# Loading the score stacks piece by piece, as each bf16 part of q and k becomes ready

A Trainium2 kernel in raw Bass, reviewed for correctness before it was run.

## The reference

~~~python
import numpy as np
import jax
import jax.numpy as jnp
def _softmax(x, axis=-1):
    return jax.nn.softmax(x, axis=axis)
def _gelu(x):
    return jax.nn.gelu(x, approximate=True)
def _silu(x):
    return jax.nn.silu(x)
def _sigmoid(x):
    return jax.nn.sigmoid(x)
def _layernorm(x, axis=-1, eps=1e-05):
    m = jnp.mean(x, axis=axis, keepdims=True)
    v = jnp.var(x, axis=axis, keepdims=True)
    return (x - m) / jnp.sqrt(v + eps)
def _scatter_add(tgt, idx, src, axis=0):
    return tgt.at[idx].add(src)
def _segment_sum(src, seg, n):
    return jax.ops.segment_sum(src, seg, n)
kernel_name = 'mk_decoder_preln_d1_seqx_r8_a776a7'
def setup_inputs(seed: int=0):
    np.random.seed(seed)
    _w = jnp.asarray
    def _rec_inputs():
        import jax
        import jax.numpy as jnp
        _rk = jax.random.key(seed)
        x = -0.0005207 + 1.001 * jax.random.normal(jax.random.fold_in(_rk, 1), (32, 128, 128), jnp.float32)
        _lenS = 128 - jax.random.randint(jax.random.fold_in(_rk, 7), (32,), 0, max(1, 128 // 4) + 1, jnp.int32)
        _lenS2 = 128 - jax.random.randint(jax.random.fold_in(_rk, 8), (32,), 0, max(1, 128 // 4) + 1, jnp.int32)
        _ctx_1024P = jax.random.normal(jax.random.fold_in(_rk, 11), (32, 16, 128), jnp.float32)
        _ctx_1024c = jax.random.dirichlet(jax.random.fold_in(_rk, 511), 0.3 * jnp.ones((16,), jnp.float32), (32, 128))
        _ctx_1024t = jnp.einsum('bsk,bkd->bsd', _ctx_1024c, _ctx_1024P)
        _ctx_1024t = _ctx_1024t * jax.lax.rsqrt(jnp.mean(jnp.square(_ctx_1024t)) + 1e-12) * 0.953939
        ctx_1024 = -0.000514642 + 1.00011 * (_ctx_1024t + 0.3 * jax.random.normal(jax.random.fold_in(_rk, 611), (32, 128, 128), jnp.float32))
        return (x, ctx_1024)
    x, ctx_1024 = _rec_inputs()
    def _L0_attn_setup():
        import jax, jax.numpy as jnp
        import numpy as np
        EPS = 1e-05
        WINDOW = 32
        N_HEADS = 16
        key = jax.random.key(seed)
        k1, k2, k3 = jax.random.split(key, 3)
        B, S, D = (2, 256, 128)
        x = jax.random.normal(k1, (B, S, D), dtype=jnp.float32)
        gamma = jnp.ones((D,), dtype=jnp.float32)
        beta = jnp.zeros((D,), dtype=jnp.float32)
        W_qkv = jax.random.normal(k2, (3 * D, D), dtype=jnp.float32) * (1.0 / np.sqrt(D))
        W_out = jax.random.normal(k3, (D, D), dtype=jnp.float32) * (1.0 / np.sqrt(D))
        return {'x': x, 'gamma': gamma, 'beta': beta, 'W_qkv': W_qkv, 'W_out': W_out}
    _L0_attn_all = _L0_attn_setup()
    _L0_attn_in = {k: v for k, v in _L0_attn_all.items() if k in ('gamma', 'beta', 'W_qkv', 'W_out')}
    del _L0_attn_all
    def _L0_xattn_setup():
        import jax, jax.numpy as jnp
        import numpy as np
        HEADS = 16
        LOCAL_ATTN_CTX = 128
        NEG = -1000000000.0
        def _split_heads(x, h):
            B, N, D = x.shape
            return x.reshape(B, N, h, D // h).transpose(0, 2, 1, 3)
        def _local_mask(n, ctx):
            idx = jnp.arange(n)
            return (jnp.abs(idx[:, None] - idx[None, :]) <= ctx).astype(jnp.float32)
        key = jax.random.key(seed)
        kq, kk, kv = jax.random.split(key, 3)
        B, N, D = (1, 256, 128)
        q = jax.random.normal(kq, (B, N, D), dtype=jnp.float32)
        k = jax.random.normal(kk, (B, N, D), dtype=jnp.float32)
        v = jax.random.normal(kv, (B, N, D), dtype=jnp.float32)
        return {'q': q, 'k': k, 'v': v}
    _L0_xattn_all = _L0_xattn_setup()
    _L0_xattn_in = {k: v for k, v in _L0_xattn_all.items() if k in ()}
    del _L0_xattn_all
    def _L0_ffn_setup():
        import jax, jax.numpy as jnp
        import numpy as np
        EPS = 1e-05
        def act_quant(x):
            scale = 127.0 / jnp.clip(jnp.max(jnp.abs(x), axis=-1, keepdims=True), EPS, None)
            q = jnp.clip(jnp.round(x * scale), -128.0, 127.0) / scale
            return x + jax.lax.stop_gradient(q - x)
        def weight_quant(w):
            scale = 1.0 / jnp.clip(jnp.mean(jnp.abs(w)), EPS, None)
            q = jnp.clip(jnp.round(w * scale), -1.0, 1.0) / scale
            return w + jax.lax.stop_gradient(q - w)
        def bitlinear(x, w):
            return act_quant(x) @ weight_quant(w).T
        key = jax.random.key(seed)
        k1, k2, k3, k4 = jax.random.split(key, 4)
        H, I = (128, 512)
        B, S = (4, 512)
        init = 0.02
        x = jax.random.normal(k1, (B, S, H), dtype=jnp.float32)
        w_gate = jax.random.normal(k2, (I, H), dtype=jnp.float32) * init
        w_up = jax.random.normal(k3, (I, H), dtype=jnp.float32) * init
        w_down = jax.random.normal(k4, (H, I), dtype=jnp.float32) * init
        return {'x': x, 'w_gate': w_gate, 'w_up': w_up, 'w_down': w_down}
    _L0_ffn_all = _L0_ffn_setup()
    _L0_ffn_in = {k: v for k, v in _L0_ffn_all.items() if k in ('w_gate', 'w_up', 'w_down')}
    del _L0_ffn_all
    return {'x': x, 'ctx_1024': ctx_1024, 'L0_attn_gamma': _L0_attn_in['gamma'], 'L0_attn_beta': _L0_attn_in['beta'], 'L0_attn_W_qkv': _L0_attn_in['W_qkv'], 'L0_attn_W_out': _L0_attn_in['W_out'], 'L0_ffn_w_gate': _L0_ffn_in['w_gate'], 'L0_ffn_w_up': _L0_ffn_in['w_up'], 'L0_ffn_w_down': _L0_ffn_in['w_down']}
def reference(x, ctx_1024, L0_attn_gamma, L0_attn_beta, L0_attn_W_qkv, L0_attn_W_out, L0_ffn_w_gate, L0_ffn_w_up, L0_ffn_w_down):
    import jax
    import jax.numpy as jnp
    def _L0_attn_ref(x, gamma, beta, W_qkv, W_out):
        import jax, jax.numpy as jnp
        import numpy as np
        EPS = 1e-05
        WINDOW = 32
        N_HEADS = 16
        B, S, D = x.shape
        H = N_HEADS
        hd = D // H
        scale = 1.0 / np.sqrt(hd)
        residual = x
        mu = jnp.mean(x, axis=-1, keepdims=True)
        var = jnp.var(x, axis=-1, keepdims=True)
        xn = (x - mu) * jax.lax.rsqrt(var + EPS) * gamma + beta
        qkv = jnp.einsum('bsd,ed->bse', xn, W_qkv)
        qkv = qkv.reshape(B, S, 3, H, hd)
        q, k, v = (qkv[:, :, 0], qkv[:, :, 1], qkv[:, :, 2])
        scores = jnp.einsum('bqhd,bkhd->bhqk', q, k) * scale
        row = jnp.arange(S)[:, None]
        col = jnp.arange(S)[None, :]
        mask = (col <= row) & (col >= row - WINDOW)
        scores = jnp.where(mask[None, None], scores, -jnp.inf)
        attn = jax.nn.softmax(scores, axis=-1)
        out = jnp.einsum('bhqk,bkhd->bqhd', attn, v).reshape(B, S, D)
        out = jnp.einsum('bsd,ed->bse', out, W_out)
        return out + residual
    def _L0_xattn_ref(q, k, v):
        import jax, jax.numpy as jnp
        import numpy as np
        HEADS = 16
        LOCAL_ATTN_CTX = 128
        NEG = -1000000000.0
        def _split_heads(x, h):
            B, N, D = x.shape
            return x.reshape(B, N, h, D // h).transpose(0, 2, 1, 3)
        def _local_mask(n, ctx):
            idx = jnp.arange(n)
            return (jnp.abs(idx[:, None] - idx[None, :]) <= ctx).astype(jnp.float32)
        B, N, D = q.shape
        qh = _split_heads(q, HEADS)
        kh = _split_heads(k, HEADS)
        vh = _split_heads(v, HEADS)
        dh = D // HEADS
        scale = 1.0 / np.sqrt(dh).astype(np.float32)
        mask = _local_mask(N, LOCAL_ATTN_CTX)
        w = jnp.einsum('bhnd,bhmd->bhnm', qh, kh) * scale
        w = w * mask + NEG * (1.0 - mask)
        w = jax.nn.softmax(w, axis=-1)
        a = jnp.einsum('bhnm,bhmd->bhnd', w, vh)
        return a.transpose(0, 2, 1, 3).reshape(B, N, D)
    def _L0_ffn_ref(x, w_gate, w_up, w_down):
        import jax, jax.numpy as jnp
        import numpy as np
        EPS = 1e-05
        def act_quant(x):
            scale = 127.0 / jnp.clip(jnp.max(jnp.abs(x), axis=-1, keepdims=True), EPS, None)
            q = jnp.clip(jnp.round(x * scale), -128.0, 127.0) / scale
            return x + jax.lax.stop_gradient(q - x)
        def weight_quant(w):
            scale = 1.0 / jnp.clip(jnp.mean(jnp.abs(w)), EPS, None)
            q = jnp.clip(jnp.round(w * scale), -1.0, 1.0) / scale
            return w + jax.lax.stop_gradient(q - w)
        def bitlinear(x, w):
            return act_quant(x) @ weight_quant(w).T
        g = bitlinear(x, w_gate)
        u = bitlinear(x, w_up)
        h = jnp.square(jax.nn.relu(g)) * u
        return bitlinear(h, w_down)
    x = x + _L0_attn_ref(_layernorm(x, axis=-1), L0_attn_gamma, L0_attn_beta, L0_attn_W_qkv, L0_attn_W_out)
    x = x + _L0_xattn_ref(_layernorm(x, axis=-1), ctx_1024, ctx_1024)
    x = x + _L0_ffn_ref(_layernorm(x, axis=-1), L0_ffn_w_gate, L0_ffn_w_up, L0_ffn_w_down)
    return x
_drawn_inputs = setup_inputs
def setup_inputs(seed=0):
    import zlib
    import numpy as np
    out = dict(_drawn_inputs(seed))
    spreads = {'L0_attn_gamma': (1.0, 0.2), 'L0_attn_beta': (0.0, 0.1)}
    factors = {'L0_ffn_w_gate': 8.0, 'L0_ffn_w_up': 8.0, 'L0_ffn_w_down': 8.0}
    for name, (base, spread) in spreads.items():
        noise = np.random.default_rng([zlib.crc32(name.encode()), seed]).standard_normal(out[name].shape)
        drawn = base * np.exp(spread * noise) if base else spread * noise
        out[name] = jnp.asarray(drawn.astype(out[name].dtype))
    for name, factor in factors.items():
        out[name] = (out[name] * factor).astype(out[name].dtype)
    return out
~~~

## The kernel before

This version passed the check below.

Parts that the change does not touch are left out, as marked.

~~~python
import struct
from contextlib import ExitStack
import concourse.bass as bass
from concourse import mybir
F32 = mybir.dt.float32
BF16 = mybir.dt.bfloat16
ALU = mybir.AluOpType
ACT = mybir.ActivationFunctionType
AX = mybir.AxisListType
B, S, D = 32, 128, 128
H = 16
HD = D // H
FF = 512
FC = FF // 128
WINDOW = 32
EPS = 1e-5
SCALE = float(HD) ** -0.5
MASKED = -1e30
ROUND = 1.5 * 2.0**23
T = 2
NG = B // T
NT = T * S
HPC = 4
CH = H // HPC
CPG = T * CH
PARTS = 3
DATA_ROWS = 6 * HD
MAX_ROW = DATA_ROWS
ROWS = 64
RING = 4
SLOT_Q = [(0, 0), (1, 0), (2, 0), (3, 1), (4, 1), (5, 2)]
SLOT_K = [(0, 0), (1, 1), (2, 2), (3, 0), (4, 1), (5, 0)]
ONE_PAIR = struct.unpack("f", struct.pack("I", 0x3F803F80))[0]
LOADS = len(SLOT_K) + len(SLOT_Q)
FIRST_HALF = {
    0: ([("zT", 0, -1)], [("sP", 0, 1), ("sbase", 0, 0)]),
    1: ([("cmT", 1, 3), ("sadd", 0, 1), ("cmax", 1, 3)], [("qk", 0, -1), ("sOT", 1, 1)]),
    2: ([("snorm", 1, 1), ("v", 0, -1)], [("split", 0, -1), ("xqT", 0, 4)]),
    3: ([("sOn", 1, 1)], [("gu", 0, 4)]),
    4: ([("sP", 1, 1)], [("smT", 0, 0), ("fmul", 0, 4), ("sadd", 1, 1), ("smax", 0, 0), ("xload", 0, -2)]),
    5: ([], [("hq", 0, 4), ("xstats", 0, 1)]),
    6: ([("gu", 1, 4), ("cOT", 0, 3)], [("hT", 0, 4), ("cout", 0, 3)]),
    7: ([("fmul", 1, 4)], [("dn", 0, 4), ("hq", 1, 4)])}
SECOND_HALF = {
    0: ([("y", 0, 4)], [("smT", 1, 0), ("smax", 1, 0), ("hT", 1, 4)]),
    1: ([("xctx", 0, 1)], [("qT", 0, 1), ("dn", 1, 4)]),
    2: ([("cOT", 1, 3)], [("y", 1, 4), ("xsplit", 0, 1), ("cout", 1, 3), ("sstats", 0, -2)]),
    3: ([("fstats", 0, 3)], [("xkeep", 0, 1)]),
    4: ([], [("cmT", 0, 2), ("cmax", 0, 2)]),
# ... lines 50 to 52 left out
def order():
    steps = []
    for half, first, second, v, lags in ((FIRST_HALF, "s1", "c2", "cpv", (0, 3)),
                                         (SECOND_HALF, "c1", "s2", "spv", (2, 0))):
        for i in range(CPG):
            steps.append((first, i, lags[0]))
            steps += half[i][0]
            steps.append((second, i, lags[1]))
            steps += half[i][1]
            if i:
                steps.append((v, i - 1, lags[1]))
        steps.append((v, CPG - 1, lags[1]))
    return steps
STEPS = order()
LAGS = [lag for _, _, lag in STEPS]
FIRST, LAST = min(LAGS), NG - 1 + max(LAGS)
LOOP_FROM = max(LAGS) + 2
LOOP_TO = LOOP_FROM + (NG - 1 + min(LAGS) - LOOP_FROM + 1) // 2 * 2
USES = {"zT": ["a"], "qk": ["a"], "v": ["c"], "smT": ["b"], "cmT": ["b"], "sOT": ["b"], "sOn": ["b"], "sP": ["c"],
        "cOT": ["b"], "qT": ["a"], "xqT": ["a"], "gu": ["a", "c"], "hT": ["a"], "dn": ["c"]}
def fills(step, i):
    if step in ("s1", "c1"):
        return [(f"p1{i % 2}", step)]
    if step in ("s2", "c2"):
        return [(f"p2{i % 2}", step), ("ring", step)]
    if step in ("spv", "cpv"):
# ... lines 79 to 93 left out
TABLE, PER_BODY = ordinals()
class Group:
    def __init__(self, v, ref):
        self.v, self.ref, self.b = v, ref, ref % 2
    def nth(self, bank, key, i):
        return (self.v - self.ref) * PER_BODY[bank] + TABLE[bank, key, i, self.ref]
def wait(eng, sem, value):
    if not isinstance(value, int) or value > 0:
        eng.wait_ge(sem, value)
def run_bodies(eng, step_of):
    def body(n, ref):
        for step, i, lag in STEPS:
            if 0 <= ref - lag < NG and step in step_of:
                step_of[step](Group(n - lag, ref - lag), i)
    for n in range(FIRST, LOOP_FROM):
        body(n, n)
# ... lines 110 to 115 left out
def build(nc, x, ctx_k, ctx_t, gamma, beta, w_qk, w_v, w_o, w_gate, w_up, w_down, out):
    with ExitStack() as stack:
        def sb(name, shape, dt=F32):
            return stack.enter_context(nc.sbuf_tensor(name, shape, dt))
        def sem(name):
            return stack.enter_context(nc.semaphore(name))
        bank = {n: stack.enter_context(nc.psum_tensor(f"bank_{n}", [128, 512], F32))
                for n in ("p10", "p11", "p20", "p21", "pv", "a", "b", "c")}
        filled = {n: sem(f"filled_{n}") for n in bank if n != "pv"}
        taken = {n: sem(f"taken_{n}") for n in bank}
# ... lines 126 to 154 left out
        s_rest = sb("s_rest", [128, 2, 2, NT])
        s_parts = sb("s_parts", [128, 2, 2, PARTS, NT], BF16)
        s_v = sb("s_v", [128, 2, T, H, 32])
        s_q = sb("s_q", [ROWS, 2, H, NT], BF16)
        s_k = sb("s_k", [ROWS, 2, H, NT], BF16)
        s_neg = sb("s_neg", [128, 2, T, H], BF16)
        s_row = sb("s_row", [H, 2, T, S], BF16)
# ... lines 162 to 164 left out
        s_o = sb("s_o", [128, T, D])
        s_onT = sb("s_onT", [128, T, S])
        x1 = sb("x1", [128, 2, T, D])
        x1c = sb("x1c", [128, 2, T, D])
        c_bn = sb("c_bn", [128, 2, T, 6])
        c_mv = sb("c_mv", [128, 2, T, 2])
        c_small = sb("c_small", [128, 2, 3, T])
        c_qn = sb("c_qn", [128, 2, T, D])
        c_kT = sb("c_kT", [128, 2, NT])
        c_kn = sb("c_kn", [128, 2, T, D])
        c_rest = sb("c_rest", [128, 2, 2, NT])
        c_parts = sb("c_parts", [128, 2, 2, PARTS, NT], BF16)
        c_v = sb("c_v", [128, 2, T, H, 32])
        c_q = sb("c_q", [ROWS, 2, H, NT], BF16)
        c_k = sb("c_k", [ROWS, 2, H, NT], BF16)
        c_neg = sb("c_neg", [128, 2, T, H], BF16)
        c_row = sb("c_row", [H, 2, T, S], BF16)
        c_oT = sb("c_oT", [128, T, 512])
        c_rs = sb("c_rs", [128, T, H])
        c_o = sb("c_o", [128, T, D])
        x2 = sb("x2", [128, 2, T, D])
        f_bn = sb("f_bn", [128, 2, T, 6])
        f_mv = sb("f_mv", [128, 2, T, 2])
        f_small = sb("f_small", [128, 2, 12, T])
        f_max = sb("f_max", [128, 2, T])
        f_inv = sb("f_inv", [128, 2, T])
        xc = sb("xc", [128, 2, T, D])
        xr = sb("xr", [128, 2, T, D])
        xq = sb("xq", [128, 2, T, D], BF16)
        xqT = sb("xqT", [128, 2, NT], BF16)
        relu = sb("relu", [128, T, FF])
        relu2 = sb("relu2", [128, T, FF])
        hid = sb("hid", [128, T, FF])
        hr = sb("hr", [128, T, FF])
        hq = sb("hq", [128, T, FF], BF16)
        hT = sb("hT", [128, T, FC, 128], BF16)
        h_small = sb("h_small", [128, T, 5])
        y_out = sb("y_out", [128, 2, T, D])
        consts_in = sem("consts_in")
        pool_set = sem("pool_set")
        stacks_set = sem("stacks_set")
        weights = sem("weights")
        weight_sums = sem("weight_sums")
        x_loaded = sem("x_loaded")
        s_stats = sem("s_stats")
        s_scales = sem("s_scales")
        s_lo = sem("s_lo")
        s_based = sem("s_based")
        s_hi = sem("s_hi")
        s_stacked = sem("s_stacked")
        s_mrow = sem("s_mrow")
        s_norm = sem("s_norm")
        c_loaded = sem("c_loaded")
        c_stats = sem("c_stats")
        c_scales = sem("c_scales")
        c_ctx = sem("c_ctx")
        c_kept = sem("c_kept")
        c_hi = sem("c_hi")
        c_lo = sem("c_lo")
        c_stacked = sem("c_stacked")
        c_mrow = sem("c_mrow")
        c_norm = sem("c_norm")
        f_stats = sem("f_stats")
        f_scales = sem("f_scales")
        f_maxed = sem("f_maxed")
        f_square = sem("f_square")
        f_hidden = sem("f_hidden")
        f_quant = sem("f_quant")
        written = sem("written")
        attn = {"s": (s_q, s_k, s_v, s_neg, s_row, s_oT), "c": (c_q, c_k, c_v, c_neg, c_row, c_oT)}
        stacked = {"s": s_stacked, "c": c_stacked}
        mrow = {"s": s_mrow, "c": c_mrow}
        POOL_SET, WEIGHT_STEPS = 15, 15
        def wait_alone(eng, sem_, value):
            if not isinstance(value, int):
                value = eng.to_reg(value)
                eng.wait_ge(pool_set, 1)
            wait(eng, sem_, value)
        x_v = x.rearrange("(g t) s d -> g s t d", t=T)
        out_v = out.rearrange("(g t) s d -> g s t d", t=T)
        ctx_k_v = ctx_k.rearrange("(g t) s d -> g s t d", t=T)
        ctx_t_v = ctx_t.rearrange("p (g n) -> g p n", n=NT)
        block = stack.enter_context(nc.Block())
        N_SSTATS, N_SSCALES, N_SLO = 2 * T, 8 + 2 * T, 2
        N_CSTATS, N_CSCALES, N_CCTX, N_CLO = 2 * T, 3 + T, 4 + T, 2
        N_FSTATS, N_FSCALES, N_FMAX = 2 * T, 13 + 2 * T, 2
        N_HID, N_NORM = 6, 2 * T
        @block.sync
        def _(sp):
            for dst, src in ((wqk[:], w_qk), (wv[:], w_v), (wo[:], w_o), (wraw[:, 0, :], w_gate),
                             (wraw[:, 1, :], w_up), (wraw[:, 2, :], w_down), (gam[:], gamma), (bet[:], beta)):
                sp.dma_start(dst, src).then_inc(consts_in, 16)
            def load_stacks(g, parts, q_stack, k_stack, sem_):
                for side, st, slots in ((0, q_stack, SLOT_Q), (1, k_stack, SLOT_K)):
                    rows = st[:].rearrange("p b h n -> p b (h n)")
                    for slot, part in slots:
                        sp.dma_start(rows[slot * HD:(slot + 1) * HD, g.b, :], parts[:, g.b, side, part, :])\
                            .then_inc(sem_, 16)
            def xload(g, i):
                wait_alone(sp, s_based, g.v - 1)
                wait_alone(sp, x_loaded, 16 * g.v)
                sp.dma_start(x_in[:, g.b, :, :], x_v[g.v]).then_inc(x_loaded, 16)
            def split(g, i):
                wait_alone(sp, s_lo, N_SLO * (g.v + 1))
                if g.ref >= 2:
                    before = Group(g.v - 2, g.ref - 2)
                    wait_alone(sp, filled["p20"], before.nth("p20", "s2", CPG - 2) + 1)
                    wait_alone(sp, filled["p21"], before.nth("p21", "s2", CPG - 1) + 1)
                load_stacks(g, s_parts, s_q, s_k, s_stacked)
            def ctx_load(g, i):
                if g.ref >= 2:
                    wait_alone(sp, c_ctx, N_CCTX * (g.v - 1))
                sp.dma_start(c_kT[:, g.b, :], ctx_t_v[g.v]).then_inc(c_loaded, 16)
                sp.dma_start(c_kn[:, g.b, :, :], ctx_k_v[g.v]).then_inc(c_loaded, 16)
            def xsplit(g, i):
                wait_alone(sp, c_lo, N_CLO * (g.v + 1))
                wait_alone(sp, c_ctx, N_CCTX * (g.v + 1))
                if g.ref >= 2:
                    before = Group(g.v - 2, g.ref - 2)
                    wait_alone(sp, filled["p20"], before.nth("p20", "c2", CPG - 2) + 1)
                    wait_alone(sp, filled["p21"], before.nth("p21", "c2", CPG - 1) + 1)
                load_stacks(g, c_parts, c_q, c_k, c_stacked)
            def max_rows(a, key):
                q_stack, row = attn[a][0], attn[a][4]
                def step(g, t):
                    wait_alone(sp, taken["b"], g.nth("b", key, t) + 1)
                    sp.dma_start(q_stack[MAX_ROW:MAX_ROW + 1, g.b, :, t * S:(t + 1) * S],
                                 row[:, g.b, t, :]).then_inc(mrow[a], 16)
                return step
            def y_store(g, t):
                if t == T - 1:
                    wait_alone(sp, taken["c"], g.nth("c", "dn", t) + 1)
                    sp.dma_start(out_v[g.v], y_out[:, g.b, :, :]).then_inc(written, 16)
            sp.wait_ge(stacks_set, 2)
            sp.wait_ge(pool_set, POOL_SET)
            run_bodies(sp, {"xload": xload, "split": split, "xstats": ctx_load, "xsplit": xsplit, "y": y_store,
                            "smax": max_rows("s", "smT"),
                            "cmax": max_rows("c", "cmT")})
            sp.wait_ge(written, 16 * NG)
        @block.gpsimd
        def _(pool):
            nc.gpsimd.memset(ident[:], 0.0).then_inc(pool_set, 1)
            nc.gpsimd.memset(ident_b[:], 0.0).then_inc(pool_set, 1)
            nc.gpsimd.memset(mask_qk[:], 0.0).then_inc(pool_set, 1)
            nc.gpsimd.memset(mask_kq[:], 0.0).then_inc(pool_set, 1)
            nc.gpsimd.memset(ones[:], 1.0).then_inc(pool_set, 1)
            nc.gpsimd.memset(minus_half[:], -0.5).then_inc(pool_set, 1)
            nc.gpsimd.memset(minus_round[:], -ROUND).then_inc(pool_set, 1)
            pool.wait_ge(pool_set, 7)
            for m in (ident, ident_b):
                nc.gpsimd.affine_select(out=m[:], in_=m[:], compare_op=ALU.not_equal, fill=1.0, base=0,
                                        pattern=[[-1, 128]], channel_multiplier=1).then_inc(pool_set, 1)
            for m, sign in ((mask_qk, 1), (mask_kq, -1)):
                nc.gpsimd.affine_select(out=m[:], in_=m[:], compare_op=ALU.is_ge, fill=MASKED, base=0,
                                        pattern=[[-sign, 128]], channel_multiplier=sign).then_inc(pool_set, 1)
            pool.wait_ge(pool_set, 11)
            for m, sign in ((mask_qk, 1), (mask_kq, -1)):
                nc.gpsimd.affine_select(out=m[:], in_=m[:], compare_op=ALU.is_ge, fill=MASKED, base=WINDOW,
                                        pattern=[[sign, 128]], channel_multiplier=-sign).then_inc(pool_set, 1)
            pool.wait_ge(pool_set, 13)
            for st, value in ((c_q, 0.0), (c_k, ONE_PAIR)):
                nc.gpsimd.memset(st[32:ROWS].rearrange("p b h n -> p (b h n)").bitcast(F32), value)\
                    .then_inc(pool_set, 1)
            def scalar(t_, g, k, t):
                return t_[:, g.b, k, t:t + 1]
            def norm_scales(g, small, mv, sem_, n, stats, n_stats):
                wait_alone(pool, stats, n_stats * (g.v + 1))
                wait_alone(pool, sem_, n * g.v)
                var, mean = mv[:, g.b, :, 1], mv[:, g.b, :, 0]
                nc.gpsimd.tensor_scalar(small[:, g.b, 0, :], var, 1.0, EPS, ALU.mult, ALU.add).then_inc(sem_, 1)
                nc.gpsimd.tensor_scalar(small[:, g.b, 2, :], mean, -1.0, 0.0, ALU.mult, ALU.add).then_inc(sem_, 1)
                wait_alone(pool, sem_, n * g.v + 1)
                nc.gpsimd.tensor_tensor(small[:, g.b, 1, :], small[:, g.b, 0, :], minus_half[:], ALU.pow)\
                    .then_inc(sem_, 1)
                wait_alone(pool, sem_, n * g.v + 3)
            def sstats(g, i):
                if g.ref >= 2:
                    before = Group(g.v - 2, g.ref - 2)
                    wait_alone(pool, filled["a"], before.nth("a", "zT", 0) + 1)
                    wait_alone(pool, s_based, g.v - 1)
                n, at = N_SSCALES, g.v * N_SSCALES
                norm_scales(g, s_small, s_mv, s_scales, n, s_stats, N_SSTATS)
                sm = s_small[:, g.b]
                nc.gpsimd.tensor_tensor(sm[:, 3, :], sm[:, 1, :], sm[:, 1, :], ALU.mult).then_inc(s_scales, 1)
                wait_alone(pool, s_scales, at + 4)
                nc.gpsimd.tensor_tensor(sm[:, 4, :], sm[:, 3, :], s_mv[:, g.b, :, 1], ALU.mult).then_inc(s_scales, 1)
                wait_alone(pool, s_scales, at + 5)
                nc.gpsimd.tensor_scalar(sm[:, 5, :], sm[:, 4, :], 1.0, EPS, ALU.mult, ALU.add).then_inc(s_scales, 1)
                wait_alone(pool, s_scales, at + 6)
                nc.gpsimd.tensor_tensor(sm[:, 6, :], sm[:, 5, :], minus_half[:], ALU.pow).then_inc(s_scales, 1)
                wait_alone(pool, s_scales, at + 7)
                nc.gpsimd.tensor_tensor(sm[:, 7, :], sm[:, 6, :], sm[:, 1, :], ALU.mult).then_inc(s_scales, 1)
                wait_alone(pool, s_scales, at + 8)
                for t in range(T):
                    nc.gpsimd.tensor_scalar(z[:, g.b, t, :], x_in[:, g.b, t, :], scalar(s_small, g, 2, t),
                                            scalar(s_small, g, 7, t), ALU.add, ALU.mult).then_inc(s_scales, 1)
                for t in range(T):
                    nc.gpsimd.tensor_scalar(y[:, g.b, t, :], x_in[:, g.b, t, :], scalar(s_small, g, 2, t),
                                            scalar(s_small, g, 1, t), ALU.add, ALU.mult).then_inc(s_scales, 1)
            def sbase(g, i):
                wait_alone(pool, s_scales, N_SSCALES * (g.v + 1))
                if g.ref >= 2:
                    wait_alone(pool, taken["c"], Group(g.v - 2, g.ref - 2).nth("c", "sP", T - 1) + 1)
                nc.gpsimd.tensor_tensor(base[:, g.b], x_in[:, g.b], y[:, g.b], ALU.add).then_inc(s_based, 1)
            def xctx(g, i):
                if g.ref >= 2:
                    before = Group(g.v - 2, g.ref - 2)
                    wait_alone(pool, ring_used, before.nth("ring", "c2", CPG - 1) + 1)
                    wait_alone(pool, c_stacked, 16 * LOADS * (g.v - 1))
                wait_alone(pool, c_loaded, 32 * (g.v + 1))
                cat = g.v * N_CCTX
                wait_alone(pool, c_ctx, cat)
                kT, rest, parts = c_kT[:, g.b], c_rest[:, g.b, 1], c_parts[:, g.b, 1]
                nc.gpsimd.tensor_scalar(parts[:, 0, :], kT, 1.0, 0.0, ALU.mult, ALU.add).then_inc(c_ctx, 1)
                wait_alone(pool, c_ctx, cat + 1)
                nc.gpsimd.tensor_tensor(rest, kT, parts[:, 0, :], ALU.subtract).then_inc(c_ctx, 1)
                wait_alone(pool, c_ctx, cat + 2)
                nc.gpsimd.tensor_scalar(parts[:, 1, :], rest, 1.0, 0.0, ALU.mult, ALU.add).then_inc(c_ctx, 1)
                wait_alone(pool, c_ctx, cat + 3)
                nc.gpsimd.tensor_tensor(parts[:, 2, :], rest, parts[:, 1, :], ALU.subtract).then_inc(c_ctx, 1)
                for t in range(T):
                    nc.gpsimd.tensor_scalar(c_v[:, g.b, t, :, 0:HD],
                                            c_kn[:, g.b, t, :].rearrange("p (h d) -> p h d", h=H),
                                            1.0, 0.0, ALU.mult, ALU.add).then_inc(c_ctx, 1)
            def xstats(g, i):
                n = N_CSCALES
                if g.ref >= 2:
                    wait_alone(pool, filled["a"], Group(g.v - 2, g.ref - 2).nth("a", "qT", 0) + 1)
                norm_scales(g, c_small, c_mv, c_scales, n, c_stats, N_CSTATS)
                for t in range(T):
# ... lines 395 to 402 left out
            def fstats(g, i):
                n = N_FSCALES
                if g.ref >= 2:
                    before = Group(g.v - 2, g.ref - 2)
                    wait_alone(pool, filled["a"], before.nth("a", "xqT", 0) + 1)
                    wait_alone(pool, f_hidden, T * N_HID * (g.v - 1))
                    wait_alone(pool, taken["c"], before.nth("c", "dn", T - 1) + 1)
                norm_scales(g, f_small, f_mv, f_scales, n, f_stats, N_FSTATS)
                for t in range(T):
# ... lines 412 to 443 left out
            pool.wait_ge(weights, 6)
            run_bodies(pool, {"sstats": sstats, "sbase": sbase, "xctx": xctx, "xstats": xstats, "xkeep": xkeep,
                              "fstats": fstats, "fmax": fmax, "finv": finv})
        @block.scalar
        def _(act):
            act.wait_ge(consts_in, 16 * 8)
            def xn_turn(g, i):
                act.wait_ge(filled["a"], g.nth("a", "zT", 0) + 1)
                if g.ref >= 2:
                    act.wait_ge(filled["c"], Group(g.v - 2, g.ref - 2).nth("c", "v", 0) + 1)
                nc.scalar.activation(xnT[:, g.b, :], bank["a"][:, 0:NT], ACT.Identity, bias=bet[:, 0:1],
                                     scale=gam[:, 0:1]).then_inc(taken["a"], 1)
            def qk_high(g, i):
                act.wait_ge(filled["a"], g.nth("a", "qk", 0) + 1)
                wait(act, s_stacked, 16 * LOADS * (g.v - 1))
                nc.scalar.copy(s_parts[:, g.b, :, 0, :], bank["a"][:].rearrange("p (s n) -> p s n", s=2)).then_inc(s_hi, 1)
            def v_take(g, i):
                act.wait_ge(filled["c"], g.nth("c", "v", 0) + 1)
                act.wait_ge(weights, 6)
                if g.ref >= 2:
                    act.wait_ge(ring_used, Group(g.v - 2, g.ref - 2).nth("ring", "s2", CPG - 1) + 1)
                nc.scalar.copy(s_v[:, g.b, :, :, 0:HD].rearrange("p t h d -> p (t h) d"),
                               bank["c"][:, 0:NT].rearrange("p (a d) -> p a d", d=HD)).then_inc(taken["c"], 1)
            def q_high(g, i):
                act.wait_ge(filled["a"], g.nth("a", "qT", 0) + 1)
                wait(act, c_stacked, 16 * LOADS * (g.v - 1))
                nc.scalar.copy(c_parts[:, g.b, 0, 0, :], bank["a"][:, 0:NT]).then_inc(c_hi, 1)
            def exps(key):
                def step(g, i):
# ... lines 473 to 475 left out
                    wait(act, ring_used, nth - RING + 1)
                    slot = (CPG * (0 if key == "c2" else 1) + i) % RING
                    nc.scalar.activation(ring[:, slot, :], bank[name][:], ACT.Exp, scale=SCALE)\
                        .then_inc(taken[name], 1)
                return step
            def take_pv(key, step2, oT, okey):
                def step(g, i):
# ... lines 483 to 486 left out
                    if g.ref >= 1:
                        act.wait_ge(filled["b"], Group(g.v - 1, g.ref - 1).nth("b", okey, t) + 1)
                    nc.scalar.copy(oT[:, t, :], bank["pv"][:]).then_inc(taken["pv"], 1)
                return step
# ... lines 491 to 493 left out
            def xq_turn(g, i):
                act.wait_ge(filled["a"], g.nth("a", "xqT", 0) + 1)
                if g.ref >= 2:
                    act.wait_ge(filled["c"], Group(g.v - 2, g.ref - 2).nth("c", "gu", T - 1) + 1)
                nc.scalar.copy(xqT[:, g.b, :], bank["a"][:, 0:NT // 2].bitcast(BF16)).then_inc(taken["a"], 1)
            def gate(g, t):
# ... lines 500 to 505 left out
            def h_round(g, t):
                act.wait_ge(pool_set, POOL_SET)
                act.wait_ge(f_hidden, N_HID * (T * g.v + t) + 6)
                if g.ref >= 1:
                    act.wait_ge(filled["a"], Group(g.v - 1, g.ref - 1).nth("a", "hT", t) + 1)
                nc.scalar.activation(hq[:, t, :], hr[:, t, :], ACT.Identity, bias=minus_round[:, 0:1])\
                    .then_inc(f_quant, 1)
            def h_turn(g, t):
                act.wait_ge(filled["a"], g.nth("a", "hT", t) + 1)
                if g.ref >= 1:
                    act.wait_ge(filled["c"], Group(g.v - 1, g.ref - 1).nth("c", "dn", t) + 1)
                nc.scalar.copy(hT[:, t, :, :].rearrange("p c n -> p (c n)"), bank["a"][:, 0:FF // 2].bitcast(BF16))\
                    .then_inc(taken["a"], 1)
            run_bodies(act, {"zT": xn_turn, "qk": qk_high, "v": v_take, "qT": q_high, "xqT": xq_turn, "s2": exps("s2"), "c2": exps("c2"),
                             "spv": take_pv("spv", "s2", s_oT, "sOT"), "cpv": take_pv("cpv", "c2", c_oT, "cOT"),
                             "sOn": on_turn, "gu": gate, "hq": h_round, "hT": h_turn})
        @block.tensor
        def _(pe):
# ... lines 524 to 526 left out
            def first_scores(a, key):
                q, k = attn[a][0], attn[a][1]
                def step(g, i):
                    name, t, c = f"p1{i % 2}", i // CH, i % CH
                    if i == 0:
                        pe.wait_ge(stacked[a], 16 * LOADS * (g.v + 1))
                    free(name, g, key, i)
                    tok = slice(t * S, (t + 1) * S)
# ... lines 535 to 544 left out
            def max_turn(a, key):
                neg = attn[a][3]
                def step(g, t):
                    free("b", g, key, t)
# ... lines 549 to 554 left out
            def second_scores(a, key):
                q, k = attn[a][0], attn[a][1]
                def step(g, i):
                    name, t, c = f"p2{i % 2}", i // CH, i % CH
# ... lines 559 to 572 left out
            def products(a, key):
                v = attn[a][2]
                key2 = a + "2"
                def step(g, i):
# ... lines 577 to 579 left out
                    if c == 0:
# ... lines 581 to 583 left out
                        else:
                            pe.wait_ge(c_ctx, N_CCTX * (g.v + 1))
                    slot = (CPG * (0 if a == "c" else 1) + i) % RING
                    for j in range(HPC):
                        last = mm(bank["pv"][32 * j:32 * j + 32, c * S:(c + 1) * S],
                                  v[:, g.b, t, c * HPC + j, :], ring[:, slot, j * S:(j + 1) * S],
                                  start=True, stop=True, skip_group_check=True)
                    last.then_inc(ring_used, 1)
# ... lines 592 to 604 left out
            def qk_project(g, i):
                free("a", g, "qk", 0)
                pe.wait_ge(taken["a"], g.nth("a", "zT", 0) + 1)
                mm(bank["a"][:, 0:NT], wqk[:, 0, :], xnT[:, g.b, :], start=True, stop=True, skip_group_check=True)
# ... lines 609 to 663 left out
            pe.wait_ge(weights, WEIGHT_STEPS)
            run_bodies(pe, {"s1": first_scores("s", "s1"), "c1": first_scores("c", "c1"),
                            "smT": max_turn("s", "smT"), "cmT": max_turn("c", "cmT"),
                            "s2": second_scores("s", "s2"), "c2": second_scores("c", "c2"),
                            "spv": products("s", "spv"), "cpv": products("c", "cpv"),
                            "zT": z_turn, "qk": qk_project, "v": v_project,
                            "sOT": lambda g, t: turn_o(g, t, "sOT", "spv", s_oT), "sOn": on_turn, "sP": out_project,
                            "cOT": lambda g, t: turn_o(g, t, "cOT", "cpv", c_oT), "qT": q_turn,
                            "xqT": xq_turn, "gu": gate_up, "hT": h_turn, "dn": down})
        @block.vector
        def _(dve):
            V = nc.vector
            for st, value in ((s_q, 0.0), (s_k, ONE_PAIR)):
                V.memset(st[32:ROWS].rearrange("p b h n -> p (b h n)").bitcast(F32), value).then_inc(stacks_set, 1)
            dve.wait_ge(consts_in, 16 * 8)
            V.tensor_reduce(wsum[:], wraw[:], AX.X, ALU.add, apply_absolute_value=True).then_inc(weights, 1)
# ... lines 680 to 682 left out
            for v in (s_v, c_v):
                V.memset(v[:].rearrange("p b t h c -> p (b t h) c")[:, :, HD:HD + 1], 1.0).then_inc(weights, 1)
            dve.wait_ge(weight_sums, 1)
            V.tensor_scalar(wmean[:], bank["pv"][:, 0:3], 1.0 / (D * FF), EPS, ALU.mult, ALU.max)\
# ... lines 687 to 699 left out
            V.tensor_scalar(wq[:], wraw[:], 1.0, None, ALU.min).then_inc(weights, 1)
            def stats(src, bn, mv, sem_, n, g):
                for t in range(T):
                    V.bn_stats(bn[:, g.b, t, :], src[:, g.b, t, :]).then_inc(sem_, 1)
                wait_alone(dve, sem_, n * g.v + T)
                for t in range(T):
                    V.bn_aggr(mv[:, g.b, t, :], bn[:, g.b, t, :]).then_inc(sem_, 1)
            def sstats(g, i):
                dve.wait_ge(x_loaded, 16 * (g.v + 1))
                wait(dve, s_scales, N_SSCALES * (g.v - 1))
                stats(x_in, s_bn, s_mv, s_stats, N_SSTATS, g)
            def split(g, i):
                dve.wait_ge(s_hi, g.v + 1)
                wait(dve, s_lo, N_SLO * g.v)
                wait(dve, s_stacked, 16 * LOADS * (g.v - 1))
                rest, parts = s_rest[:, g.b], s_parts[:, g.b]
                V.tensor_tensor(rest, bank["a"][:].rearrange("p (s n) -> p s n", s=2), parts[:, :, 0, :], ALU.subtract).then_inc(taken["a"], 1)
                dve.wait_ge(taken["a"], g.nth("a", "qk", 0) + 1)
                V.tensor_copy(parts[:, :, 1, :], rest).then_inc(s_lo, 1)
                dve.wait_ge(s_lo, N_SLO * g.v + 1)
                V.tensor_tensor(parts[:, :, 2, :], rest, parts[:, :, 1, :], ALU.subtract).then_inc(s_lo, 1)
            def maxima(a, key):
                neg = attn[a][3]
                def step(g, i):
                    name, t, c = f"p1{i % 2}", i // CH, i % CH
                    dve.wait_ge(filled[name], g.nth(name, key, i) + 1)
                    if g.ref >= 2 and c == 0:
                        dve.wait_ge(filled["b"], Group(g.v - 2, g.ref - 2).nth("b", a + "mT", t) + 1)
                    V.tensor_reduce(neg[:, g.b, t, c * HPC:(c + 1) * HPC],
                                    bank[name][:].rearrange("p (j k) -> p j k", j=HPC), AX.X, ALU.max,
                                    negate=True).then_inc(taken[name], 1)
                return step
            def max_take(a, key):
                row = attn[a][4]
                def step(g, t):
                    dve.wait_ge(filled["b"], g.nth("b", key, t) + 1)
# ... lines 736 to 738 left out
                return step
            def normalise(g, t, key, rs, o, sem_, per):
                heads = bank["b"][:].rearrange("p (h c) -> p h c", c=32)
                dve.wait_ge(filled["b"], g.nth("b", key, t) + 1)
                wait(dve, sem_, per * (T * g.v + t))
                V.reciprocal(rs[:, t, :], heads[:, :, HD]).then_inc(sem_, 1)
                dve.wait_ge(sem_, per * (T * g.v + t) + 1)
                return V.tensor_tensor(o[:, t, :].rearrange("p (h d) -> p h d", h=H), heads[:, :, 0:HD],
                                       rs[:, t, :].unsqueeze(2).to_broadcast([128, H, HD]), ALU.mult)
            def snorm(g, t):
                if g.ref >= 1:
                    dve.wait_ge(filled["b"], Group(g.v - 1, g.ref - 1).nth("b", "sOn", t) + 1)
                normalise(g, t, "sOT", s_rs, s_o, s_norm, 1).then_inc(taken["b"], 1)
            def sadd(g, t):
# ... lines 753 to 757 left out
                V.tensor_tensor(x1[:, g.b, t, :], bank["c"][:, 0:D], base[:, g.b, t, :], ALU.add)\
                    .then_inc(taken["c"], 1)
            def xstats(g, i):
                dve.wait_ge(taken["c"], g.nth("c", "sP", T - 1) + 1)
                wait(dve, c_scales, N_CSCALES * (g.v - 1))
                stats(x1, c_bn, c_mv, c_stats, N_CSTATS, g)
            def xsplit(g, i):
                dve.wait_ge(c_hi, g.v + 1)
                wait(dve, c_lo, N_CLO * g.v)
                rest, parts = c_rest[:, g.b, 0], c_parts[:, g.b, 0]
                V.tensor_tensor(rest, bank["a"][:, 0:NT], parts[:, 0, :], ALU.subtract).then_inc(taken["a"], 1)
                dve.wait_ge(taken["a"], g.nth("a", "qT", 0) + 1)
                V.tensor_copy(parts[:, 1, :], rest).then_inc(c_lo, 1)
                dve.wait_ge(c_lo, N_CLO * g.v + 1)
                V.tensor_tensor(parts[:, 2, :], rest, parts[:, 1, :], ALU.subtract).then_inc(c_lo, 1)
            def cout(g, t):
                at = 2 * (T * g.v + t)
                normalise(g, t, "cOT", c_rs, c_o, c_norm, 2).then_inc(taken["b"], 1)
                dve.wait_ge(taken["b"], g.nth("b", "cOT", t) + 1)
                if g.ref >= 2:
                    dve.wait_ge(taken["c"], Group(g.v - 2, g.ref - 2).nth("c", "dn", t) + 1)
                    dve.wait_ge(f_scales, N_FSCALES * (g.v - 1))
                dve.wait_ge(c_kept, g.v + 1)
# ... lines 781 to 816 left out
            def y_sum(g, t):
                dve.wait_ge(filled["c"], g.nth("c", "dn", t) + 1)
                wait(dve, written, 16 * (g.v - 1))
                V.scalar_tensor_tensor(out=y_out[:, g.b, t, :], in0=bank["c"][:, 0:D], scalar=h_small[:, t, 4:5],
                                       in1=x2[:, g.b, t, :], op0=ALU.mult, op1=ALU.add).then_inc(taken["c"], 1)
            run_bodies(dve, {"sstats": sstats, "split": split, "s1": maxima("s", "s1"), "c1": maxima("c", "c1"),
                             "smax": max_take("s", "smT"), "cmax": max_take("c", "cmT"),
                             "snorm": snorm, "sadd": sadd, "xstats": xstats, "xsplit": xsplit, "cout": cout,
                             "fstats": fstats, "fmax": fmax, "finv": finv, "fmul": fmul, "y": y_sum})
def kernel(x, ctx_1024, L0_attn_gamma, L0_attn_beta, L0_attn_W_qkv, L0_attn_W_out, L0_ffn_w_gate, L0_ffn_w_up,
# ... lines 827 to 832 left out
    def by_dim(w):
        return w.reshape(H, HD, D).transpose(2, 1, 0).reshape(D, D)
    arrays = {
        "x": np.asarray(x),
        "ctx_k": ctx,
        "ctx_t": ctx.reshape(B, S, H, HD).transpose(3, 2, 0, 1).reshape(D, B * S),
        "gamma": np.asarray(L0_attn_gamma).reshape(D, 1),
        "beta": np.asarray(L0_attn_beta).reshape(D, 1),
# ... lines 841 to 849 left out
    args = [nc.dram_tensor(f"in_{n}", a.shape, mybir.dt.from_np(a.dtype), kind="ExternalInput").ap()
            for n, a in arrays.items()]
    out = nc.dram_tensor("out", (B, S, D), F32, kind="ExternalOutput").ap()
# ... lines 853 to 856 left out
~~~

## The change

Each group's q and k are split into three bf16 parts, and DMAs on the sync queue copy the parts into the stacked operands of the score matmuls. The old code issued all twelve copies of a group after the last part was ready. The new code issues the self side's high parts at the `qk` step and the cross q side's at `xsplit`, the middle and low parts as the Vector engine finishes them, and the cross-attention key parts at `xctx`, once GpSimd has split them. The copies then overlap the splitting, and the first scores of a group wait less.

~~~diff
--- before.py
+++ after.py
@@ -231,8 +231,9 @@
         f_hidden = sem("f_hidden")
         f_quant = sem("f_quant")
         written = sem("written")
         attn = {"s": (s_q, s_k, s_v, s_neg, s_row, s_oT), "c": (c_q, c_k, c_v, c_neg, c_row, c_oT)}
+        parts_of = {"s": s_parts, "c": c_parts}
         stacked = {"s": s_stacked, "c": c_stacked}
         mrow = {"s": s_mrow, "c": c_mrow}
         POOL_SET, WEIGHT_STEPS = 15, 15
         def wait_alone(eng, sem_, value):
@@ -253,38 +254,51 @@
         def _(sp):
             for dst, src in ((wqk[:], w_qk), (wv[:], w_v), (wo[:], w_o), (wraw[:, 0, :], w_gate),
                              (wraw[:, 1, :], w_up), (wraw[:, 2, :], w_down), (gam[:], gamma), (bet[:], beta)):
                 sp.dma_start(dst, src).then_inc(consts_in, 16)
-            def load_stacks(g, parts, q_stack, k_stack, sem_):
-                for side, st, slots in ((0, q_stack, SLOT_Q), (1, k_stack, SLOT_K)):
-                    rows = st[:].rearrange("p b h n -> p b (h n)")
-                    for slot, part in slots:
-                        sp.dma_start(rows[slot * HD:(slot + 1) * HD, g.b, :], parts[:, g.b, side, part, :])\
-                            .then_inc(sem_, 16)
+            def load_stack(g, a, side, of_parts):
+                rows = attn[a][side][:].rearrange("p b h n -> p b (h n)")
+                for slot, part in (SLOT_Q, SLOT_K)[side]:
+                    if part in of_parts:
+                        sp.dma_start(rows[slot * HD:(slot + 1) * HD, g.b, :], parts_of[a][:, g.b, side, part, :])\
+                            .then_inc(stacked[a], 16)
+            def stacks_free(g, a):
+                if g.ref >= 2:
+                    before = Group(g.v - 2, g.ref - 2)
+                    wait_alone(sp, filled["p20"], before.nth("p20", a + "2", CPG - 2) + 1)
+                    wait_alone(sp, filled["p21"], before.nth("p21", a + "2", CPG - 1) + 1)
             def xload(g, i):
                 wait_alone(sp, s_based, g.v - 1)
                 wait_alone(sp, x_loaded, 16 * g.v)
                 sp.dma_start(x_in[:, g.b, :, :], x_v[g.v]).then_inc(x_loaded, 16)
+            def high_parts(g, i):
+                stacks_free(g, "s")
+                wait_alone(sp, s_hi, g.v + 1)
+                load_stack(g, "s", 0, (0,))
+                load_stack(g, "s", 1, (0,))
             def split(g, i):
+                wait_alone(sp, s_lo, N_SLO * g.v + 1)
+                load_stack(g, "s", 0, (1,))
+                load_stack(g, "s", 1, (1,))
                 wait_alone(sp, s_lo, N_SLO * (g.v + 1))
-                if g.ref >= 2:
-                    before = Group(g.v - 2, g.ref - 2)
-                    wait_alone(sp, filled["p20"], before.nth("p20", "s2", CPG - 2) + 1)
-                    wait_alone(sp, filled["p21"], before.nth("p21", "s2", CPG - 1) + 1)
-                load_stacks(g, s_parts, s_q, s_k, s_stacked)
+                load_stack(g, "s", 0, (2,))
+                load_stack(g, "s", 1, (2,))
             def ctx_load(g, i):
                 if g.ref >= 2:
                     wait_alone(sp, c_ctx, N_CCTX * (g.v - 1))
                 sp.dma_start(c_kT[:, g.b, :], ctx_t_v[g.v]).then_inc(c_loaded, 16)
                 sp.dma_start(c_kn[:, g.b, :, :], ctx_k_v[g.v]).then_inc(c_loaded, 16)
+            def k_parts(g, i):
+                stacks_free(g, "c")
+                wait_alone(sp, c_ctx, N_CCTX * (g.v + 1))
+                load_stack(g, "c", 1, range(PARTS))
             def xsplit(g, i):
+                wait_alone(sp, c_hi, g.v + 1)
+                load_stack(g, "c", 0, (0,))
+                wait_alone(sp, c_lo, N_CLO * g.v + 1)
+                load_stack(g, "c", 0, (1,))
                 wait_alone(sp, c_lo, N_CLO * (g.v + 1))
-                wait_alone(sp, c_ctx, N_CCTX * (g.v + 1))
-                if g.ref >= 2:
-                    before = Group(g.v - 2, g.ref - 2)
-                    wait_alone(sp, filled["p20"], before.nth("p20", "c2", CPG - 2) + 1)
-                    wait_alone(sp, filled["p21"], before.nth("p21", "c2", CPG - 1) + 1)
-                load_stacks(g, c_parts, c_q, c_k, c_stacked)
+                load_stack(g, "c", 0, (2,))
             def max_rows(a, key):
                 q_stack, row = attn[a][0], attn[a][4]
                 def step(g, t):
                     wait_alone(sp, taken["b"], g.nth("b", key, t) + 1)
@@ -296,9 +310,10 @@
                     wait_alone(sp, taken["c"], g.nth("c", "dn", t) + 1)
                     sp.dma_start(out_v[g.v], y_out[:, g.b, :, :]).then_inc(written, 16)
             sp.wait_ge(stacks_set, 2)
             sp.wait_ge(pool_set, POOL_SET)
-            run_bodies(sp, {"xload": xload, "split": split, "xstats": ctx_load, "xsplit": xsplit, "y": y_store,
+            run_bodies(sp, {"xload": xload, "qk": high_parts, "split": split, "xstats": ctx_load, "xctx": k_parts,
+                            "xsplit": xsplit, "y": y_store,
                             "smax": max_rows("s", "smT"),
                             "cmax": max_rows("c", "cmT")})
             sp.wait_ge(written, 16 * NG)
         @block.gpsimd
~~~

## The check

The check is the build for the chip, then a run in the instruction-level simulator with its race detector on. The run must end, and the outputs must be finite and agree with the reference within bounds. The ways it can end:

A. it passes
B. a data race: two accesses to the same memory (SBUF, PSUM or DRAM) that nothing orders, a PSUM bank conflict among them
C. a semaphore race: a wait that different increments can meet, or an increment or clear that is not ordered with a wait and can change what the wait sees
D. deadlock or hang: instructions wait on each other for ever, whether the build finds the cycle, the simulator stops, or the run times out
E. NaN or inf turns up in an output or on the way
F. wrong values: finite, but they differ from the reference by more than the check allows
G. a read of memory that was never written or still holds another tile's data, or an access out of bounds
H. the build refuses the kernel: no space, an operand or instruction that the hardware rules do not allow, or a check of the builder such as low-precision accumulation
I. the chip stops the program with an error

## The review, before the run

**Counts.** `SLOT_Q` has 3, 2 and 1 slots for parts 0, 1 and 2, and so does `SLOT_K`. The self side issues 6 + 4 + 2 = 12 copies. The cross side issues 6 in `k_parts` and 3 + 2 + 1 in `xsplit`, again 12. The PE wait `16 * LOADS * (g.v + 1)` therefore still means a whole group.

**Producers of the parts.**
- Part 0 of the self side comes from `qk_high`, which increments `s_hi` once per group. SP waits for `g.v + 1`.
- Part 1 is the first `s_lo` increment and part 2 the second. The waits are `2g+1` and `2g+2`.
- The cross q side uses `c_hi` and `c_lo` in the same way.
- Cross k waits for all `N_CCTX` increments before reading.
- The Vector engine now writes parts 1 and 2 while DMAs read part 0 or 1. The bytes are disjoint. The old kernel already interleaved strided accesses this way: max-row DMAs for one `t` ran beside PE reads of the other.

**Reuse of the stacks.** `stacks_free` keeps the old waits on the last two second-score fills of group g-2, and it runs before the first copy in both `high_parts` and `k_parts`. Rows 0–47 stay disjoint from `MAX_ROW` = 48.

**Reuse of the parts.** `qk_high`, DVE `split`, `q_high` and pool `xctx` still wait for all loads of group g-2.

**s_stacked across groups.** Copies of group g+1 need `s_hi`, hence PE `qk` of g+1. That step follows `s1` 0 of group g, which has waited for all of g's loads. Increments of two groups cannot mix.

**c_stacked across groups.** This deserves the least trust. The old copies followed `qT`, which PE runs after `c1` 0 of group g-1. `k_parts` no longer has that chain.
- In iteration n, g = n-1. SP first passes `smax` 1 of group n. Its `taken["b"]` wait follows PE `smT` 1, which follows `c1` 0 of group n-2 = g-1. The groups are therefore ordered.
- At n = NG = 16, `smax` of group 16 does not exist. `k_parts` of group 15 then waits only for `c2` of group 13 and for `c_ctx`. Neither shows that PE has passed its wait for group 14's loads.
- PE's wait for 192·15 = 2880 could on paper count increments of group 15.

In the run, the group 14 copies were issued almost a whole iteration earlier. Group 15's copies also need the pool `xctx` chain, which starts only after the last `cpv` of the first half. No early pass of the wait is likely.

Whether the detector objects can be judged from `written`, which looks just as loose. The waits on `written` alone show only stores up to g-2 complete when store g is issued, and `y_sum` of g+1 then waits for `16 * g`. By those waits alone, store g could meet that wait in place of store g-1, yet the kernel passed. Both stores come from SP, as do all stack copies. The explicit `x_loaded` wait in `xload` points the other way. The Trainium skill's DMA page (DMA: Bandwidth & Descriptors) says completion is not FIFO per issuing engine, so a wait for `16 * LOADS * g.v` in `k_parts` would be sounder.

**Deadlock.** At `qk`, SP waits on PE and ACT work that needs only copies issued earlier; `cmax` 1 comes first in SP's order. At `xctx`, the pool needs `c_loaded`, issued in the first half, and `ring_used` of g-2. `smax` 1, which PE needs next, is issued before `k_parts`. No cycle was found.

**Ordinals and loop.** `high_parts` uses lag -1 and `k_parts` lag 1, the lags of the functions they were split from. The `Group` arithmetic and the `TABLE` lookups are unchanged. SP gains about four register waits per body, still far fewer than the pool issues.

**Numerics, shapes and initialisation.** The copies have the same sources, destinations and dtypes. Rows 48–63 are still set before SP starts.

Chances: A 60, B 6, C 25, D 4, E 0.5, F 1.5, G 0.5, H 2, I 0.5.
Forecast: A

## The result

The version failed with a semaphore race.

~~~text
SemaphoreRace: SP (I-687) increments semaphore 137:c_stacked from 2880 to 2896 and is not ordered after PE (I-6741)'s wait for it >= 2880, which can be met by SP (I-660) (incremented it to 2704), SP (I-661) (incremented it to 2720), SP (I-662) (incremented it to 2736), SP (I-663) (incremented it to 2752), SP (I-664) (incremented it to 2768), SP (I-665) (incremented it to 2784), SP (I-669) (incremented it to 2800), SP (I-670) (incremented it to 2816), SP (I-671) (incremented it to 2832), SP (I-673) (incremented it to 2848), SP (I-674) (incremented it to 2864), SP (I-676) (incremented it to 2880) and also by SP (I-661) (incremented it to 2720), SP (I-662) (incremented it to 2736), SP (I-663) (incremented it to 2752), SP (I-664) (incremented it to 2768), SP (I-665) (incremented it to 2784), SP (I-669) (incremented it to 2800), SP (I-670) (incremented it to 2816), SP (I-671) (incremented it to 2832), SP (I-673) (incremented it to 2848), SP (I-674) (incremented it to 2864), SP (I-676) (incremented it to 2880) and this update: on hardware the wait may pass after either.
~~~

## The repair

A later version passed the same check. Against the failing version:

~~~diff
--- before.py
+++ after.py
@@ -281,43 +281,43 @@
                 load_stack(g, "s", 1, (1,))
                 wait_alone(sp, s_lo, N_SLO * (g.v + 1))
                 load_stack(g, "s", 0, (2,))
                 load_stack(g, "s", 1, (2,))
             def ctx_load(g, i):
                 if g.ref >= 2:
                     wait_alone(sp, c_ctx, N_CCTX * (g.v - 1))
                 sp.dma_start(c_kT[:, g.b, :], ctx_t_v[g.v]).then_inc(c_loaded, 16)
                 sp.dma_start(c_kn[:, g.b, :, :], ctx_k_v[g.v]).then_inc(c_loaded, 16)
-            def k_parts(g, i):
+            def q_parts(g, i):
                 stacks_free(g, "c")
+                wait_alone(sp, c_hi, g.v + 1)
+                load_stack(g, "c", 0, (0,))
                 wait_alone(sp, c_ctx, N_CCTX * (g.v + 1))
                 load_stack(g, "c", 1, range(PARTS))
             def xsplit(g, i):
-                wait_alone(sp, c_hi, g.v + 1)
-                load_stack(g, "c", 0, (0,))
                 wait_alone(sp, c_lo, N_CLO * g.v + 1)
                 load_stack(g, "c", 0, (1,))
                 wait_alone(sp, c_lo, N_CLO * (g.v + 1))
                 load_stack(g, "c", 0, (2,))
             def max_rows(a, key):
                 q_stack, row = attn[a][0], attn[a][4]
                 def step(g, t):
                     wait_alone(sp, taken["b"], g.nth("b", key, t) + 1)
                     sp.dma_start(q_stack[MAX_ROW:MAX_ROW + 1, g.b, :, t * S:(t + 1) * S],
                                  row[:, g.b, t, :]).then_inc(mrow[a], 16)
                 return step
             def y_store(g, t):
                 if t == T - 1:
                     wait_alone(sp, taken["c"], g.nth("c", "dn", t) + 1)
                     sp.dma_start(out_v[g.v], y_out[:, g.b, :, :]).then_inc(written, 16)
             sp.wait_ge(stacks_set, 2)
             sp.wait_ge(pool_set, POOL_SET)
-            run_bodies(sp, {"xload": xload, "qk": high_parts, "split": split, "xstats": ctx_load, "xctx": k_parts,
+            run_bodies(sp, {"xload": xload, "qk": high_parts, "split": split, "xstats": ctx_load, "qT": q_parts,
                             "xsplit": xsplit, "y": y_store,
                             "smax": max_rows("s", "smT"),
                             "cmax": max_rows("c", "cmT")})
             sp.wait_ge(written, 16 * NG)
         @block.gpsimd
         def _(pool):
             nc.gpsimd.memset(ident[:], 0.0).then_inc(pool_set, 1)
             nc.gpsimd.memset(ident_b[:], 0.0).then_inc(pool_set, 1)
             nc.gpsimd.memset(mask_qk[:], 0.0).then_inc(pool_set, 1)
~~~

## Which parts matter

Each of these was run through the same check:

- only the part of the repair at lines 295 to 296 (from `wait_alone(sp, c_hi, g.v + 1)`) of the failing version: deadlocked ("DeadlockException: Deadlock detected! / simulate(): machine quiescent with 6 timeline(s) still parked — deadlock: /   core 0 I-165: parked on SemWait { wait: SyncWait { sync_type: semaphore, id: 113, ant_name: Some("taken_b"), wait_mode: sem_ge_imm, wait_value: Some(14), wait_reg: None }, receive_overhead_ns: 0 }")
- the repair without its part at lines 295 to 296 (from `wait_alone(sp, c_hi, g.v + 1)`) of the failing version: failed with a data race ("RaceCondition: Single-core race (core 0) / WRITE(c_q) without proper synchronization with prior op WRITE(c_q) that updates c_stacked to 16, but this WRITE only waited on c_stacked >= 0. Both are SDMA packets (numbered per (queue, engine) ring, over the whole run, in the order their producers registered them): prior is packets on HWDGE queue of SP (qSPDynamicHW) engines 0,1,2,3,4,5,6,7 (#54 on engine 0); current is packets on HWDGE queue of SP (qSPDynamicHW) engines 0,1,2,3,4,5,6,7 (#63 on engine 0): same ring (engine 0), but no packet from #54 up to (not")

## Why

**Which copies the message names.** `LOADS` is 12, so a group adds 192 to `c_stacked`. The reported wait for 2880 = 192·15 is `pe.wait_ge(stacked[a], 16 * LOADS * (g.v + 1))` in `c1` 0 of group 14. The twelve increments from 2704 to 2880 are group 14's. They come as six, three, two and one, which is `k_parts` followed by the three loads of `xsplit`. I-687 takes the count from 2880 to 2896, so it is the first copy of group 15. In the failing version that copy is issued by `k_parts`.

**What is missing.** The message's second list drops I-660 and adds I-687. Eleven copies of group 14 and one of group 15 also make 192. Nothing makes SP issue I-687 after PE has passed its wait:
- `xctx` has lag 1, so group 15 is handled in body 16. `c1` has lag 2, so group 14 is handled in the same body.
- `stacks_free` waits for `c2` of group 13. That is lag 3, in the first half of body 16, before `c1` 0.
- `c_ctx` comes from pool `xctx`. It waits for `ring_used` of group 13, `c_loaded`, and `c_stacked` up to 192·14 only.

In earlier bodies SP first passes `smax` 1 of group n. That needs PE's `smT` 1, which follows `c1` 0. In body 16 the test `0 <= ref - lag < NG` drops `smax` of group 16, and the accidental edge is lost.

The old code waited for `c_lo` before any copy. That count rests on `c_hi`, hence on PE's `qT`. PE runs `qT` of group 15 after `c1` 0 of group 14.

**What the repair does.** `q_parts` puts `wait_alone(sp, c_hi, g.v + 1)` before the group's first `c_stacked` copy. ACT raises `c_hi` after `filled["a"]` of `qT`, so PE has by then passed its wait for the previous group. This is a real ordering, not a silenced check.

Changing the key from `xctx` to `qT` does not move SP. In `STEPS` only `s2` 1 stands between the two, and SP has no function for it.

**The runs of parts.** Deleting only the `c_hi` wait and the part-0 load from `xsplit` leaves nine copies, 144 per group. PE's `c1` 0 of group 0, in body 2, needs 192. SP's next copies, `k_parts` of group 1, stand behind `smax` 1 of group 2. That step waits for PE's `smT` 1, which PE reaches only after `c1` 0. The value 14 on `taken_b` fits that `smax`, provided the left-out schedule lines hold `sOT` 0 and `sOn` 0 at lag 0.

Keeping those lines beside `q_parts` loads q's part 0 twice. The reported write-write race on `c_q` is packets #54 and #63. They are nine apart, which fits three q copies and six k copies. So the deletion only balances the added load; it does not cure the semaphore race.

**Smallest repair (not run).** Put `wait_alone(sp, c_hi, g.v + 1)` first in `k_parts` and leave `xsplit` as it is. A wait there for `16 * LOADS * g.v` on `c_stacked` is another candidate, also not run.

**Not settled.** Nothing shown says why the checker accepts `written`, which looks loose in a similar way. No run separates the added `c_hi` wait from the moved load.

## On a chip

By the code, group 14's copies are also issued about a body earlier; no chip run is shown.

## The review in hindsight

The review found the exact place. It named `c_stacked` as least trustworthy, saw that `smax` of group 16 does not exist, and wrote that PE's wait for 2880 could count increments of group 15. It then chose A, with 25 on C.

The first wrong step is to rest the forecast on "No early pass of the wait is likely." That argues from timing, while the race detector asks whether anything orders the increment after the wait. The review had already found no such ordering for group 15.

The second is "Whether the detector objects can be judged from `written`". It assumed that the two semaphores would be judged alike. The code shows that they differ: the stores span 128 partitions, while the stack copies write 8 rows each, twelve to a group. Whether this is why `written` passes is not shown, but it made the comparison unsafe.

The sentence "The old copies followed `qT`, which PE runs after `c1` 0 of group g-1" already held the ordering that the change had dropped and the repair restores. The clearance of `s_stacked` was right, by the same kind of chain: `s_hi` leads to PE `qk`, which follows `s1` 0.

## What to carry to other kernels

When DMAs are issued earlier, list what their old waits proved by the way, and find a new line that proves each of those things. For a counting semaphore shared by successive groups, check whether the first increment of the next group is ordered after every wait for the previous total, or at least after all the increments which that total counts. Check this also in the last bodies of a skewed schedule, where a step of a group that does not exist takes its ordering edge with it. An argument that the increments lie far apart in time does not answer a race detector.
